# A change to a kernel

A Trainium2 kernel in raw Bass. Each change is traced through the code before it is run; then its result is given, and at the end why.

## The inputs

From the reference program:

~~~python
kernel_name = 'mk_audio_tower_d2_tok_aud1d768_r4_a55e33'
~~~

The reference program's inputs, by name, type and shape:

~~~text
x: float32 [32, 40000]
L0_tok_mel_filters: float32 [40, 51]
L0_tok_dct: float32 [13, 40]
L0_tok_w_proj: float32 [13, 192]
L0_tok_b_proj: float32 [192]
L0_attn_proj_w: float32 [192, 192]
L0_attn_proj_b: float32 [192]
L0_ffn_router_w: float32 [8, 192]
L0_ffn_router_b: float32 [8]
L0_ffn_expert_w: float32 [8, 192, 192]
L0_ffn_expert_b: float32 [8, 192]
L1_attn_Wk: float32 [192, 192]
L1_attn_Wq: float32 [192, 192]
L1_attn_Wv: float32 [192, 192]
L1_ffn_enc_w: float32 [192, 64]
L1_ffn_enc_b: float32 [64]
L1_ffn_sw_w: float32 [64, 8]
L1_ffn_sw_b: float32 [8]
L1_ffn_w1: float32 [8, 192, 64]
L1_ffn_b1: float32 [8, 64]
L1_ffn_w2: float32 [8, 64, 192]
L1_ffn_b2: float32 [8, 192]
~~~

## The kernel

This version passes the check below. Parts that the changes do not touch are left out, as marked.

~~~python
from contextlib import ExitStack
import concourse.bass as bass
from concourse import mybir
# ... lines 4 to 10 stand in the diff
FRAME, HOP = 100, 160
TOKENS = 1 + (AUDIO - FRAME) // HOP
T = TOKENS // 2
BINS = FRAME // 2 + 1
MEL, MFCC = 40, 13
C = 192
CH = C // 2
QUERIES = 64
# ... lines 19 to 24 stand in the diff
FIRST_LOOPED = 8
END_LOOPED = CLIPS
def tower(nc, x, dft, ident, iota, expert_rows, mel_w, dct_w, embed_w, attn_w, attn_b,
          router_w, expert_w, wq, wk, wv, enc_w, switch_w, w1, w2, b2, out):
    frames = x.rearrange("b (t p n) -> b p t n", t=2, n=HOP)
    out_tokens = out.rearrange("b (t p) c -> b p t c", t=2)
    with ExitStack() as ctx:
        def sb(name, shape, dt=F32):
            return ctx.enter_context(nc.sbuf_tensor(name, shape, dt))
        def ps(name, shape, dt=F32):
            return ctx.enter_context(nc.psum_tensor(name, shape, dt))
        def sem(name):
            return ctx.enter_context(nc.semaphore(name))
        dft_sb = sb("dft_sb", [FRAME, 2 * BINS])
# ... lines 39 to 62 stand in the diff
        frame_sb = [sb(f"frame_sb{i}", [T, 2, FRAME]) for i in range(2)]
# ... lines 64 to 72 left out
        y0_t = sb("y0_t", [CH, 2, TOKENS])
        probs_b = sb("probs_b", [T, 2, QUERIES])
        rsum_b = sb("rsum_b", [QUERIES, 1])
# ... lines 76 to 82 stand in the diff
        top_exp = sb("top_exp", [T, 2, 8])
        exp_sum = sb("exp_sum", [T, 2])
        denom = sb("denom", [T, 2])
        denom1 = sb("denom1", [T, 2])
# ... lines 87 to 93 left out
        y2 = sb("y2", [T, 2, C])
        y2_sq = sb("y2_sq", [T, 2, C])
        clip_sums = sb("clip_sums", [T, 2, 2])
        clip_moments = sb("clip_moments", [128, 2])
        mean_sq = sb("mean_sq", [128, 1])
# ... lines 99 to 106 stand in the diff
        probs_t = sb("probs_t", [T, 2, TOKENS])
        sum_d = sb("sum_d", [T, 2])
# ... lines 109 to 124 stand in the diff
        bank_a = ps("bank_a", [128, 512])
        bank_b = ps("bank_b", [128, 512])
        bank_c = ps("bank_c", [128, 512])
        bank_d = ps("bank_d", [128, 512])
        bank_d2 = ps("bank_d2", [128, 512])
        bank_e = ps("bank_e", [128, 512])
        bank_x = [ps(f"bank_x{i}", [128, 512]) for i in range(2)]
        def halves(bank, rows, n):
# ... lines 133 to 138 stand in the diff
        s_stored = [sem(f"s_stored{i}") for i in range(2)]
        pe_frames, pe_dft, pe_mel, pe_embed = (sem(n) for n in ("pe_frames", "pe_dft", "pe_mel", "pe_embed"))
        pe_y0t, pe_scores_b, pe_mix_b, pe_proj_b = (sem(n) for n in ("pe_y0t", "pe_scores_b", "pe_mix_b", "pe_proj_b"))
        pe_y1t, pe_router, pe_expert = (sem(n) for n in ("pe_y1t", "pe_router", "pe_expert"))
        pe_clip, pe_y2t, pe_qk, pe_values, pe_scores_d, pe_probs_t, pe_mix_d = (
# ... lines 144 to 155 stand in the diff
        ve_moments = [sem(f"ve_moments{k}") for k in range(4)]
        ve_own = sem("ve_own")
        po_rdev = [sem(f"po_rdev{k}") for k in range(4)]
        po_shift2, po_h1, po_h2, po_clip_rdev, po_own = (
# ... lines 160 to 174 left out
        def settled(eng):
            eng.nop(nofuse=True)
        def old(b, back):
            return not isinstance(b, int) or b >= back
        LOADS_SP = [
            (ident_sb[:, :], ident), (dft_sb[:, :], dft), (mel_sb[:, :], mel_w), (dct_sb[:, :], dct_w),
# ... lines 181 to 203 stand in the diff
                    if old(a, 2):
                        sp.wait_ge(pe_frames, a - 1)
                    src = frames[a] if isinstance(a, int) else frames[bass.ds(a, 1)].rearrange(
# ... lines 207 to 218 left out
        def _(pool):
            pool.memset(log_eps[:, :], 1e-6)
            pool.memset(minus_half[:, :], -0.5)
            pool.memset(mean_w[:, :], 1.0 / (TOKENS * C))
# ... lines 223 to 232 stand in the diff
                pool.wait_ge(ve_moments[k], b + 1)
                settled(pool)
                pool.tensor_scalar(var_eps[k][:, :], moments[k][:, :, 1], EPS, None,
                                   ALU.add).then_inc(po_own, 1)
# ... lines 237 to 239 left out
            def step(j, par, clip):
# ... lines 241 to 250 left out
                if d is not None:
                    pool.wait_ge(ve_clip_var, d + 1)
                    settled(pool)
                    pool.tensor_scalar(clip_var_eps[:, :], clip_var[:, :], EPS, None,
                                       ALU.add).then_inc(po_own, 1)
# ... lines 256 to 262 stand in the diff
                    if old(b, 2):
# ... lines 264 to 282 left out
                if x_ is not None:
# ... lines 284 to 290 left out
                    pool.tensor_tensor(shift2[:, :], moments[2][:, :, 0], rdev[2][:, :],
                                       ALU.mult).then_inc(po_own, 1)
                    own = own + 1
                    pool.wait_ge(po_own, own)
                    settled(pool)
# ... lines 296 to 302 stand in the diff
                return j * total - sum(n * STAGES[s] for s, n in counts)
            run(pool, step)
        @block.scalar
# ... lines 306 to 316 stand in the diff
                    act.wait_ge(pe_frames, a + 1)
                    act.activation(frame_t[:, :], bank_a[0:FRAME, 0:TOKENS], ACT.Copy).then_inc(ac_frame_t, 1)
                if b is not None:
                    act.wait_ge(pe_y0t, b + 1)
                    act.activation(y0_t[:, :, :], halves(bank_b, CH, TOKENS), ACT.Copy).then_inc(ac_y0t, 1)
                if c is not None:
                    act.wait_ge(pe_y1t, c + 1)
# ... lines 324 to 337 stand in the diff
                                   bias=log_eps[0:MEL, :]).then_inc(ac_log, 1)
                if b is not None:
                    act.wait_ge(pe_scores_b, b + 1)
                    act.activation(probs_b[QUERIES:T, 0, :], bank_b[QUERIES:T, 0:QUERIES], ACT.Exp,
# ... lines 342 to 352 stand in the diff
                        act.activation(route_exp[:, t, :], best[:, t, :], ACT.Exp, bias=neg_best[:, t:t + 1],
# ... lines 354 to 362 stand in the diff
                    for t in range(2):
                        act.activation(probs_d[:, t, :], bank_d[0:T, t * TOKENS:(t + 1) * TOKENS], ACT.Exp,
                                       bias=neg_max[:, t:t + 1],
                                       accum_out=sum_d[:, t:t + 1]).then_inc(ac_probs_d, 1)
                if e is not None:
# ... lines 368 to 374 stand in the diff
                    act.wait_ge(po_shift2, x_ + 1)
                    if old(x_, 1):
                        act.wait_ge(pe_y2t, x_)
                    for t in range(2):
                        act.activation(y2[:, t, :], h2[xp][:, t, :], ACT.Identity, scale=rdev[2][:, t:t + 1],
                                       bias=shift2[:, t:t + 1], accum_out=clip_sums[:, t, 0:1])
                        last = act.activation(y2_sq[:, t, :], h2[xp][:, t, :], ACT.Square,
                                              scale=rdev[2][:, t:t + 1], bias=shift2[:, t:t + 1],
                                              accum_out=clip_sums[:, t, 1:2])
                    last.then_inc(ac_y2, 1)
            run(act, step)
        @block.tensor
        def _(pe):
# ... lines 388 to 418 stand in the diff
                cp = par
                if a is not None:
                    half_count = (a // 2 + 1) * 16 if isinstance(a, int) else (a + (2 - par)) * 8
                    pe.wait_ge(s_frames[par], half_count)
# ... lines 423 to 428 left out
                if b is not None:
# ... lines 430 to 432 left out
                    transposes(bank_b, y0[bp]).then_inc(pe_y0t, 1)
                if c is not None:
# ... lines 435 to 446 stand in the diff
                    pe.wait_ge(ac_y2, d + 1)
                    if old(d, 1):
                        pe.wait_ge(ve_h3, d)
                    for t in range(2):
# ... lines 451 to 476 stand in the diff
                    for t in range(2):
                        for k in range(2):
                            last = pe.matmul(bank_b[0:T, t * QUERIES:(t + 1) * QUERIES],
                                             y0_t[:, k, t * T:(t + 1) * T], y0_t[:, k, 0:QUERIES],
                                             start=(k == 0), stop=(k == 1))
# ... lines 482 to 510 stand in the diff
                    pe.wait_ge(ac_log, a + 1)
                    for t in range(2):
                        last = pe.matmul(halves(bank_a, T, C)[:, t, :], log_mel[:, t * T:(t + 1) * T],
                                         embed_sb[:, :], start=True, stop=True)
                    last.then_inc(pe_embed, 1)
# ... lines 516 to 522 stand in the diff
                    for i in range(3):
                        kk = QUERIES + (i == 0)
                        last = pe.matmul(bank_b[0:QUERIES, 0:C], mix_b[0:kk, i:C:3],
# ... lines 526 to 536 stand in the diff
                for g in range(2):
                    if e is not None:
                        if g == 0:
                            pe.wait_ge(ve_hot_t, e + 1)
# ... lines 541 to 543 left out
                            pe.wait_ge(ve_masked, 2 * e + 1)
# ... lines 545 to 559 stand in the diff
                        for k in range(2):
                            for t in range(2):
                                last = pe.transpose(bank_d[0:T, k * TOKENS + t * T:k * TOKENS + (t + 1) * T],
                                                    probs_d[:, t, k * T:(k + 1) * T], ident_sb[0:T, 0:T])
# ... lines 564 to 576 left out
                if e is not None:
                    pe.wait_ge(ve_masked, 2 * e + 2)
                    for t in range(2):
                        for n in range(4):
# ... lines 581 to 587 stand in the diff
            run(pe, step)
        @block.vector
# ... lines 590 to 595 stand in the diff
                dve.wait_ge(ve_own, own + 2)
                if old(b, 1):
                    dve.wait_ge(po_shift2 if k == 2 else po_rdev[k], b)
                settled(dve)
# ... lines 600 to 620 left out
            def step(j, par, clip):
# ... lines 622 to 629 left out
                if d is not None:
# ... lines 631 to 633 left out
                    dve.tensor_tensor(mean_sq[:, :], clip_moments[:, 0:1], clip_moments[:, 0:1],
                                      ALU.mult).then_inc(ve_own, 1)
                    dve.wait_ge(ve_own, own + 2)
                    dve.tensor_tensor(clip_var[:, :], clip_moments[:, 1:2], mean_sq[:, :],
# ... lines 638 to 649 stand in the diff
                    own = own + 4
                    dve.wait_ge(ve_own, own)
                    dve.tensor_tensor(pick_hot[:, :, :, :],
                                      iota_sb[0:T, :].unsqueeze(1).unsqueeze(1).to_broadcast([T, 2, 2, EXPERTS]),
# ... lines 654 to 656 left out
                if e is not None:
# ... lines 658 to 661 left out
                    dve.wait_ge(ve_own, own + 2)
                    dve.tensor_scalar(neg_best[:, :], best[:, :, 0], -1.0, None, ALU.mult).then_inc(ve_best, 1)
                    for t in range(2):
                        dve.max_index(best_at[:, t, :], best[:, t, :],
# ... lines 666 to 688 stand in the diff
                    dve.tensor_tensor(pick_w[:, :, :], top_exp[:, :, 0:2],
                                      rdenom[:, :].unsqueeze(2).to_broadcast([T, 2, 2]),
                                      ALU.mult).then_inc(ve_own, 1)
                    dve.wait_ge(ve_own, own + 4)
# ... lines 693 to 699 left out
                if b is not None:
                    dve.wait_ge(pe_mix_b, b + 1)
                    dve.reciprocal(rsum_b[:, :], bank_b[0:QUERIES, C:C + 1]).then_inc(ve_own, 1)
                    own = own + 1
                    dve.wait_ge(ve_own, own)
                    dve.tensor_scalar(mix_b[0:QUERIES, :], bank_b[0:QUERIES, 0:C], rsum_b[:, :], None,
# ... lines 706 to 713 stand in the diff
# ... lines 714 to 716 left out
                    dve.tensor_copy(h0[par][:, :, :], halves(bank_a, T, C)).then_inc(ve_h0, 1)
# ... lines 718 to 807 left out
    def rows(*parts):
        return np.concatenate([np.atleast_2d(p) for p in parts], axis=0)
# ... lines 810 to 851 left out
~~~

## The check

Each version is built for the chip and then run in the instruction-level simulator with its race detector on. The run must end, and the outputs must be finite and agree with the reference within bounds. A version can fail by a data race, a semaphore race, a deadlock, NaN or inf, wrong values, a read of memory that it has not written, or a refusal by the build. The simulator fills memory that was never written with NaN and refuses most reads of bytes that still belong to an earlier tile.

## Change 1, to the kernel above

~~~diff
--- before.py
+++ after.py
@@ -4,7 +4,7 @@
 ALU = mybir.AluOpType
 ACT = mybir.ActivationFunctionType
 F32 = mybir.dt.float32
-BF16 = mybir.dt.bfloat16
+F16 = mybir.dt.float16
 U32 = mybir.dt.uint32
 AX_X = mybir.AxisListType.X
 CLIPS, AUDIO = 32, 40000
@@ -19,6 +19,13 @@
 EXPERTS = 8
 HID = 64
 EPS = 1e-5
+KA = 128
+KB = C - KA
+BIAS_H, BIAS_L = 64, 96
+KG = BIAS_L + 1
+EXPERT_SCALE = 64.0
+HIDDEN_SCALE = 16.0
+VALUE_SCALE = 64.0
 PAIR = 2 * C
 STAGES = {"A": 0, "B": 1, "C": 2, "X": 3, "D": 4, "E": 5, "store": 6}
 LAST = STAGES["store"]
@@ -39,24 +46,33 @@
         ident_sb = sb("ident_sb", [128, 128])
         iota_sb = sb("iota_sb", [128, EXPERTS])
         rows_f = sb("rows_f", [EXPERTS, EXPERTS * HID])
-        rows_b = sb("rows_b", [EXPERTS, EXPERTS * HID], BF16)
+        rows_h = sb("rows_h", [EXPERTS, EXPERTS * HID], F16)
         mel_sb = sb("mel_sb", [2 * BINS, MEL])
         dct_sb = sb("dct_sb", [MFCC + 1, MEL + 1])
         embed_in = sb("embed_in", [MFCC + 1, C])
         embed_sb = sb("embed_sb", [MEL + 1, C])
         attn_sb = sb("attn_sb", [QUERIES + 1, 3, C])
-        router_sb = sb("router_sb", [CH + 1, 2, EXPERTS])
-        expert_sb = sb("expert_sb", [CH + 1, 2, EXPERTS * C])
+        router_f = sb("router_f", [128, 3, EXPERTS])
+        router_h = sb("router_h", [128, 4, EXPERTS], F16)
+        expert_f = sb("expert_f", [128, 3, EXPERTS * C])
+        expert_h = sb("expert_h", [128, 4, EXPERTS * C], F16)
+        w1_f = sb("w1_f", [128, 3, EXPERTS * HID])
+        w1_h = sb("w1_h", [128, 4, EXPERTS * HID], F16)
+        wv_f = sb("wv_f", [128, 2, C])
+        wv_h = sb("wv_h", [128, 4, C], F16)
+        qk_f = sb("qk_f", [128, 2, 256])
+        qk_h = sb("qk_h", [128, 4, 256], F16)
+        switch_f = sb("switch_f", [128, 3, EXPERTS])
+        switch_h = sb("switch_h", [128, 4, EXPERTS], F16)
         wq_sb = sb("wq_sb", [CH, 2, C])
         wk_sb = sb("wk_sb", [CH, 2, C])
-        qk_sb = sb("qk_sb", [CH, 2, C])
-        wv_sb = sb("wv_sb", [CH, 2, C])
         enc_sb = sb("enc_sb", [HID + 1, C + 1])
         switch_in = sb("switch_in", [HID + 1, EXPERTS])
-        switch_sb = sb("switch_sb", [CH + 1, 2, EXPERTS])
-        w1_sb = sb("w1_sb", [CH + 1, 2, EXPERTS * HID])
         w2_sb = sb("w2_sb", [128, 4, C])
-        b2_sb = sb("b2_sb", [EXPERTS, C])
+        b2_f = sb("b2_f", [72, C])
+        b2_part = [sb(f"b2_part{i}", [72, C], F16) for i in range(3)]
+        b2_rest = [sb(f"b2_rest{i}", [72, C]) for i in range(2)]
+        b2_h = sb("b2_h", [72, C], F16)
         mean_w = sb("mean_w", [T, 128])
         log_eps = sb("log_eps", [128, 1])
         minus_half = sb("minus_half", [128, 2])
@@ -76,7 +92,8 @@
         mix_b = sb("mix_b", [QUERIES + 1, C])
         h1 = [sb(f"h1_{i}", [T, 2, C]) for i in range(2)]
         y1 = sb("y1", [T, 2, C])
-        y1_t = [sb(f"y1_t{i}", [CH + 1, 2, TOKENS]) for i in range(2)]
+        y1_s = [sb(f"y1_s{i}", [128, 3, TOKENS], F16) for i in range(2)]
+        y1_g = [sb(f"y1_g{i}", [128, TOKENS], F16) for i in range(2)]
         top = sb("top", [T, 2, 8])
         top_at = sb("top_at", [T, 2, 8], U32)
         neg_top = sb("neg_top", [T, 2])
@@ -99,8 +116,12 @@
         clip_var = sb("clip_var", [128, 1])
         clip_var_eps = sb("clip_var_eps", [128, 1])
         clip_rdev = sb("clip_rdev", [128, 1])
-        xn_t = sb("xn_t", [CH, 2, TOKENS])
-        qk_t = sb("qk_t", [CH, 2, TOKENS])
+        clip_mean = sb("clip_mean", [128, 1])
+        clip_shift = sb("clip_shift", [128, 1])
+        xn = sb("xn", [T, 2, C])
+        xn_s = sb("xn_s", [128, 3, TOKENS], F16)
+        qk_th = sb("qk_th", [128, 2, TOKENS], F16)
+        qk_tl = sb("qk_tl", [128, 2, TOKENS], F16)
         values = sb("values", [T, 2, C])
         neg_max = sb("neg_max", [T, 2])
         probs_d = sb("probs_d", [T, 2, TOKENS])
@@ -109,16 +130,16 @@
         rsum_d = sb("rsum_d", [T, 2])
         h3 = [sb(f"h3_{i}", [T, 2, C]) for i in range(2)]
         y3 = sb("y3", [T, 2, C])
-        y3_t = sb("y3_t", [CH + 1, 2, TOKENS])
+        y3_s = sb("y3_s", [128, 3, TOKENS], F16)
+        y3_g = sb("y3_g", [128, TOKENS], F16)
         best = sb("best", [T, 2, 8])
         best_at = sb("best_at", [T, 2, 8], U32)
         neg_best = sb("neg_best", [T, 2])
         route_exp = sb("route_exp", [T, 2, 8])
         route_sum = sb("route_sum", [T, 2])
         route_prob = sb("route_prob", [T, 2])
-        hot = sb("hot", [T, 2, EXPERTS])
-        hot_t = sb("hot_t", [EXPERTS, TOKENS])
-        hot_tb = sb("hot_tb", [EXPERTS, TOKENS], BF16)
+        hot = sb("hot", [T, 2, 96])
+        hot_t = sb("hot_t", [72, TOKENS], F16)
         act_h = sb("act_h", [128, 4, TOKENS])
         act_m = sb("act_m", [128, 4, TOKENS])
         out_sb = [sb(f"out_sb{i}", [T, 2, C]) for i in range(2)]
@@ -133,6 +154,10 @@
             return bank[0:rows, 0:2 * n].rearrange("p (t n) -> p t n", t=2)
         s_load = sem("s_load")
         s_ones = sem("s_ones")
+        s_high = sem("s_high")
+        s_split = sem("s_split")
+        s_b2 = sem("s_b2")
+        s_zero = sem("s_zero")
         s_fold = sem("s_fold")
         s_folded = sem("s_folded")
         s_frames = [sem(f"s_frames{i}") for i in range(2)]
@@ -144,12 +169,13 @@
             sem(n) for n in ("pe_clip", "pe_y2t", "pe_qk", "pe_values", "pe_scores_d", "pe_probs_t", "pe_mix_d"))
         pe_y3t, pe_switch, pe_hot_t, pe_mask, pe_hidden, pe_out = (
             sem(n) for n in ("pe_y3t", "pe_switch", "pe_hot_t", "pe_mask", "pe_hidden", "pe_out"))
-        ac_frame_t, ac_power, ac_log, ac_y0t, ac_probs_b, ac_y1t, ac_top_exp = (
-            sem(n) for n in ("ac_frame_t", "ac_power", "ac_log", "ac_y0t", "ac_probs_b", "ac_y1t", "ac_top_exp"))
-        ac_sums, ac_y2, ac_qk, ac_values, ac_probs_d, ac_y3t, ac_route_exp, ac_gelu = (
-            sem(n) for n in ("ac_sums", "ac_y2", "ac_qk", "ac_values", "ac_probs_d", "ac_y3t", "ac_route_exp", "ac_gelu"))
+        ac_frame_t, ac_power, ac_log, ac_y0t, ac_probs_b, ac_y1g, ac_top_exp = (
+            sem(n) for n in ("ac_frame_t", "ac_power", "ac_log", "ac_y0t", "ac_probs_b", "ac_y1g", "ac_top_exp"))
+        ac_y2, ac_xn, ac_xnt, ac_qk, ac_values, ac_probs_d, ac_y3g, ac_route_exp, ac_gelu = (
+            sem(n) for n in ("ac_y2", "ac_xn", "ac_xnt", "ac_qk", "ac_values", "ac_probs_d", "ac_y3g", "ac_route_exp", "ac_gelu"))
         ve_h0, ve_y0, ve_mix_b, ve_h1, ve_y1, ve_top, ve_mix_w, ve_pair, ve_combined = (
             sem(n) for n in ("ve_h0", "ve_y0", "ve_mix_b", "ve_h1", "ve_y1", "ve_top", "ve_mix_w", "ve_pair", "ve_combined"))
+        ve_y1s, ve_y3s, ve_qk = (sem(n) for n in ("ve_y1s", "ve_y3s", "ve_qk"))
         ve_clip_var, ve_xnt, ve_max_d, ve_probs_t, ve_h3, ve_y3, ve_best, ve_hot, ve_hot_t, ve_masked, ve_out = (
             sem(n) for n in ("ve_clip_var", "ve_xnt", "ve_max_d", "ve_probs_t", "ve_h3", "ve_y3", "ve_best", "ve_hot",
                              "ve_hot_t", "ve_masked", "ve_out"))
@@ -181,23 +207,28 @@
             (embed_in[:, :], embed_w), (iota_sb[:, :], iota), (rows_f[:, :], expert_rows),
             (attn_sb[0:QUERIES, :, :], attn_w.rearrange("(a q) o -> q a o", q=QUERIES)),
             (attn_sb[QUERIES:QUERIES + 1, 0, :], attn_b),
-            (router_sb[:, 0, :], router_w[0:CH + 1, :]),
-            (router_sb[:, 1, :], router_w[CH:C + 1, :]),
-            (enc_sb[:, :], enc_w), (switch_in[:, :], switch_w), (b2_sb[:, :], b2),
-            (expert_sb[0:CH, 0, :], expert_w[0:CH, :]),
-            (expert_sb[:, 1, :], expert_w[CH:C + 1, :]),
+            (enc_sb[:, :], enc_w), (switch_in[:, :], switch_w),
             (wq_sb[:, :, :], wq.rearrange("(t p) n -> p t n", t=2)),
             (wk_sb[:, :, :], wk.rearrange("(t p) n -> p t n", t=2)),
-            (wv_sb[:, :, :], wv.rearrange("(t p) n -> p t n", t=2)),
-            (w1_sb[0:CH, 0, :], w1[0:CH, :]),
-            (w1_sb[:, 1, :], w1[CH:C + 1, :]),
             (w2_sb[:, :, :], w2.rearrange("(t p) n -> p t n", t=4)),
         ]
+        for dst, src in ((router_f, router_w), (wv_f, wv), (w1_f, w1), (expert_f, expert_w)):
+            LOADS_SP += [(dst[:, 0, :], src[0:KA, :]), (dst[0:KB, 1, :], src[KA:C, :]),
+                         (dst[KB:128, 1, :], src[KA:C, :])]
+            if src.shape[0] > C:
+                LOADS_SP += [(dst[p:p + 1, 2, :], src[C:C + 1, :]) for p in (BIAS_H, BIAS_L)]
+        B2_LOADS = [(b2_f[p:p + EXPERTS, :], b2) for p in (0, 32, 64)]
         LOADED = 16 * len(LOADS_SP)
+        SPLITS = [(router_f, router_h, EXPERT_SCALE, True), (wv_f, wv_h, VALUE_SCALE, False),
+                  (w1_f, w1_h, HIDDEN_SCALE, True), (expert_f, expert_h, EXPERT_SCALE, True),
+                  (qk_f, qk_h, 1.0, False), (switch_f, switch_h, 1.0, True)]
         @block.sync
         def _(sp):
             for dst, src in LOADS_SP:
                 sp.dma_start(dst, src).then_inc(s_load, 16)
+            sp.wait_ge(s_zero, 1)
+            for dst, src in B2_LOADS:
+                sp.dma_start(dst, src).then_inc(s_b2, 16)
             def step(j, par, clip):
                 a, e = clip("A"), clip("store")
                 if a is not None:
@@ -223,10 +254,15 @@
             pool.memset(log_mel[:, :], 1.0)
             pool.memset(mix_b[:, :], 1.0)
             pool.memset(probs_b[:, :, :], 0.0)
-            pool.memset(y3_t[:, :, :], 1.0)
+            pool.memset(b2_f[:, :], 0.0).then_inc(s_zero, 1)
+            pool.memset(b2_h[:, :], 0.0)
+            pool.memset(hot[:, :, :], 0.0)
+            for parts in (router_h, expert_h, w1_h, switch_h):
+                pool.memset(parts[:, 3, :], 0.0)
             for i in range(2):
-                pool.memset(y1_t[i][:, :, :], 1.0)
                 pool.memset(y0[i][:, :, :], 1.0)
+            for g in (y1_g[0], y1_g[1], y3_g):
+                pool.memset(g[:, :], 0.0)
             pool.memset(neg_top[:, :], 0.0).then_inc(s_ones, 1)
             pool.wait_ge(s_ones, 1)
             def layernorm(k, b):
@@ -256,7 +292,16 @@
                     own = own + 1
                     pool.wait_ge(po_own, own)
                     pool.tensor_tensor(clip_rdev[:, :], clip_var_eps[:, :], minus_half[:, 0:1],
-                                       ALU.pow).then_inc(po_clip_rdev, 1)
+                                       ALU.pow).then_inc(po_own, 1)
+                    own = own + 1
+                    pool.wait_ge(po_own, own)
+                    pool.tensor_tensor(clip_mean[:, :], clip_moments[:, 0:1], clip_rdev[:, :],
+                                       ALU.mult).then_inc(po_own, 1)
+                    own = own + 1
+                    pool.wait_ge(po_own, own)
+                    settled(pool)
+                    pool.tensor_scalar(clip_shift[:, :], clip_mean[:, :], -1.0, None,
+                                       ALU.mult).then_inc(po_clip_rdev, 1)
                 if b is not None:
                     bp = (par + STAGES["B"]) % 2
                     pool.wait_ge(ve_y0, b + 1)
@@ -296,7 +341,7 @@
                     pool.tensor_scalar(shift2[:, :], shift2[:, :], -1.0, None,
                                        ALU.mult).then_inc(po_shift2, 1)
             def pool_own_before(clip, j):
-                counts = [("A", 1), ("B", 1), ("D", 2), ("X", 2)]
+                counts = [("A", 1), ("B", 1), ("D", 4), ("X", 2)]
                 if isinstance(j, int):
                     return sum(n * min(max(j - STAGES[s], 0), CLIPS) for s, n in counts)
                 total = sum(n for _, n in counts)
@@ -306,11 +351,25 @@
         def _(act):
             act.wait_ge(s_load, LOADED)
             act.wait_ge(s_ones, 1)
-            act.activation(rows_b[:, :], rows_f[:, :], ACT.Copy).then_inc(s_folded, 1)
+            act.activation(rows_h[:, :], rows_f[:, :], ACT.Copy).then_inc(s_folded, 1)
             act.wait_ge(s_fold, 1)
             act.activation(embed_sb[:, :], bank_a[0:MEL + 1, 0:C], ACT.Copy).then_inc(s_folded, 1)
-            act.activation(qk_sb[:, :, :], halves(bank_b, CH, C), ACT.Copy).then_inc(s_folded, 1)
-            act.activation(switch_sb[:, :, :], halves(bank_c, CH + 1, EXPERTS), ACT.Copy).then_inc(s_folded, 1)
+            for n, bank in ((0, bank_b), (1, bank_d)):
+                act.activation(qk_f[:, n, 0:C], bank[:, 0:C], ACT.Copy)
+                act.activation(qk_f[:, n, C:256], bank[:, KA:C], ACT.Copy).then_inc(s_folded, 1)
+            act.activation(switch_f[:, 0, :], bank_c[:, 0:EXPERTS], ACT.Copy)
+            act.activation(switch_f[:, 1, :], bank_c[:, EXPERTS:2 * EXPERTS], ACT.Copy)
+            for p in (BIAS_H, BIAS_L):
+                last = act.activation(switch_f[p:p + 1, 2, :], bank_e[p:p + 1, 0:EXPERTS], ACT.Copy)
+            last.then_inc(s_folded, 1)
+            act.wait_ge(s_folded, 5)
+            for full, parts, scale, bias in SPLITS:
+                act.activation(parts[:, 0, :], full[:, 0, :], ACT.Copy, scale=scale)
+                last = act.activation(parts[:, 2, :], full[:, 1, :], ACT.Copy, scale=scale)
+                if bias:
+                    for p in (BIAS_H, BIAS_L):
+                        last = act.activation(parts[p:p + 1, 3, :], full[p:p + 1, 2, :], ACT.Copy, scale=scale)
+                last.then_inc(s_high, 1)
             def step(j, par, clip):
                 a, b, c, x_, d, e = (clip(s) for s in "ABCXDE")
                 if a is not None:
@@ -324,14 +383,22 @@
                     if old(c, 2):
                         act.wait_ge(pe_expert, 8 * (c - 1))
                     cp = (par + STAGES["C"]) % 2
-                    act.activation(y1_t[cp][0:CH, :, :], halves(bank_c, CH, TOKENS),
-                                   ACT.Copy).then_inc(ac_y1t, 1)
+                    act.activation(y1_s[cp][:, 0:2, :], halves(bank_c, 128, TOKENS), ACT.Copy)
+                    act.activation(y1_g[cp][0:KB, :], bank_c[KB:128, TOKENS:2 * TOKENS],
+                                   ACT.Copy).then_inc(ac_y1g, 1)
                 if e is not None:
                     act.wait_ge(pe_y3t, e + 1)
-                    act.activation(y3_t[0:CH, :, :], halves(bank_e, CH, TOKENS), ACT.Copy).then_inc(ac_y3t, 1)
+                    act.activation(y3_s[:, 0:2, :], halves(bank_e, 128, TOKENS), ACT.Copy)
+                    act.activation(y3_g[0:KB, :], bank_e[KB:128, TOKENS:2 * TOKENS], ACT.Copy).then_inc(ac_y3g, 1)
                 if a is not None:
                     act.wait_ge(pe_dft, a + 1)
                     act.activation(power[:, :], bank_a[0:2 * BINS, 0:TOKENS], ACT.Square).then_inc(ac_power, 1)
+                if d is not None:
+                    act.wait_ge(po_clip_rdev, d + 1)
+                    for t in range(2):
+                        last = act.activation(xn[:, t, :], y2[:, t, :], ACT.Identity, scale=clip_rdev[0:T, :],
+                                              bias=clip_shift[0:T, :])
+                    last.then_inc(ac_xn, 1)
                 if a is not None:
                     act.wait_ge(pe_mel, a + 1)
                     act.activation(log_mel[0:MEL, :], bank_a[0:MEL, 0:TOKENS], ACT.Ln,
@@ -342,11 +409,14 @@
                                    scale=0.25)
                     act.activation(probs_b[:, 1, :], bank_b[0:T, QUERIES:2 * QUERIES], ACT.Exp,
                                    scale=0.25).then_inc(ac_probs_b, 1)
+                if d is not None:
+                    act.wait_ge(pe_y2t, d + 1)
+                    act.activation(xn_s[:, 0:2, :], halves(bank_d, 128, TOKENS), ACT.Copy).then_inc(ac_xnt, 1)
                 if c is not None:
                     act.wait_ge(ve_top, c + 1)
                     for t in range(2):
                         act.activation(top_exp[:, t, :], top[:, t, :], ACT.Exp, bias=neg_top[:, t:t + 1],
-                                       accum_out=exp_sum[:, t:t + 1]).then_inc(ac_top_exp, 1)
+                                       scale=1.0 / EXPERT_SCALE, accum_out=exp_sum[:, t:t + 1]).then_inc(ac_top_exp, 1)
                 if e is not None:
                     act.wait_ge(ve_best, e + 1)
                     for t in range(2):
@@ -354,9 +424,10 @@
                                        accum_out=route_sum[:, t:t + 1]).then_inc(ac_route_exp, 1)
                 if d is not None:
                     act.wait_ge(pe_qk, d + 1)
-                    act.activation(qk_t[:, :, :], halves(bank_d, CH, TOKENS), ACT.Copy).then_inc(ac_qk, 1)
+                    act.activation(qk_th[:, :, :], halves(bank_d, 128, TOKENS), ACT.Copy).then_inc(ac_qk, 1)
                     act.wait_ge(pe_values, d + 1)
-                    act.activation(values[:, :, :], halves(bank_d2, T, C), ACT.Copy).then_inc(ac_values, 1)
+                    act.activation(values[:, :, :], halves(bank_d2, T, C), ACT.Copy,
+                                   scale=1.0 / VALUE_SCALE).then_inc(ac_values, 1)
                     act.wait_ge(ve_max_d, d + 1)
                     if old(d, 1):
                         act.wait_ge(ve_h3, d)
@@ -368,7 +439,7 @@
                     for g in range(2):
                         act.wait_ge(pe_hidden, 2 * e + g + 1)
                         act.activation(act_h[:, 2 * g:2 * g + 2, :], halves(bank_c, 128, TOKENS),
-                                       ACT.Gelu).then_inc(ac_gelu, 1)
+                                       ACT.Gelu, scale=1.0 / HIDDEN_SCALE).then_inc(ac_gelu, 1)
                 if x_ is not None:
                     xp = (par + STAGES["X"]) % 2
                     act.wait_ge(ve_combined, 8 * x_ + 8)
@@ -388,31 +459,59 @@
             pe.wait_ge(s_load, LOADED)
             pe.wait_ge(s_ones, 1)
             pe.matmul(bank_a[0:MEL + 1, 0:C], dct_sb[:, :], embed_in[:, :], start=True, stop=True)
-            for m in range(2):
-                for k in range(2):
-                    pe.matmul(halves(bank_b, CH, C)[:, m, :], wq_sb[:, k, m * CH:(m + 1) * CH], wk_sb[:, k, :],
-                              start=(k == 0), stop=(k == 1))
-            pe.matmul(bank_c[0:CH + 1, 0:EXPERTS], enc_sb[:, 0:CH + 1], switch_in[:, :], start=True, stop=True)
-            pe.matmul(bank_c[0:CH + 1, EXPERTS:2 * EXPERTS], enc_sb[:, CH:C + 1], switch_in[:, :],
-                      start=True, stop=True).then_inc(s_fold, 1)
-            pe.wait_ge(s_folded, 4)
+            for bank, m0, m1 in ((bank_b, 0, KA), (bank_d, KA, C)):
+                for p in range(0, 128, m1 - m0):
+                    for k in range(2):
+                        pe.matmul(bank[p:p + m1 - m0, 0:C], wq_sb[:, k, m0:m1], wk_sb[:, k, :],
+                                  start=(k == 0), stop=(k == 1))
+            pe.matmul(bank_c[:, 0:EXPERTS], enc_sb[:, 0:KA], switch_in[:, :], start=True, stop=True)
+            for p in (0, KB):
+                pe.matmul(bank_c[p:p + KB, EXPERTS:2 * EXPERTS], enc_sb[:, KA:C], switch_in[:, :],
+                          start=True, stop=True)
+            last = pe.matmul(bank_e[:, 0:EXPERTS], enc_sb[:, C:C + 1].to_broadcast([HID + 1, 128]),
+                             switch_in[:, :], start=True, stop=True)
+            last.then_inc(s_fold, 1)
+            pe.wait_ge(s_folded, 5)
+            pe.wait_ge(s_split, len(SPLITS) + 1)
+            def passes(act_s, act_g, parts, cols, toks):
+                high, mixed, low = (act_s[:, n, toks] for n in range(3))
+                if act_g is None:
+                    last_act, kg = act_s[KB:128, 1, toks], slice(KB, 128)
+                else:
+                    last_act, kg = act_g[0:KG, toks], slice(0, KG)
+                return [(high, parts[:, 0, cols]), (high, parts[:, 1, cols]), (low, parts[:, 0, cols]),
+                        (mixed, parts[:, 2, cols]), (last_act, parts[kg, 3, cols])]
+            def token_major(out_ap, *operands):
+                five = passes(*operands)
+                for n, (a_, w_) in enumerate(five):
+                    last = pe.matmul(out_ap, a_, w_, start=(n == 0), stop=(n == len(five) - 1))
+                return last
+            def feature_major(out_ap, *operands):
+                five = passes(*operands)
+                for n, (a_, w_) in enumerate(five):
+                    last = pe.matmul(out_ap, w_, a_, start=(n == 0), stop=(n == len(five) - 1))
+                return last
+            def half(t):
+                return slice(t * T, (t + 1) * T)
+            def split_transposes(bank, src):
+                for t in range(2):
+                    pe.transpose(bank[:, t * T:(t + 1) * T], src[:, t, 0:KA], ident_sb[0:T, 0:T])
+                for t in range(2):
+                    last = pe.transpose(bank[:, TOKENS + t * T:TOKENS + (t + 1) * T],
+                                        src[:, t, KB:C], ident_sb[0:T, 0:T])
+                return last
             def transposes(bank, src):
                 for k in range(2):
                     for t in range(2):
                         last = pe.transpose(bank[0:CH, k * TOKENS + t * T:k * TOKENS + (t + 1) * T],
                                             src[:, t, k * CH:(k + 1) * CH], ident_sb[0:T, 0:T])
                 return last
-            def rows(half):
-                return CH + half
             def experts(x_, xp, g):
                 t, pair = g // 4, g % 4
                 if g >= 2 or old(x_, 1):
                     pe.wait_ge(ve_combined, 8 * x_ + g - 1)
-                for k in range(2):
-                    last = pe.matmul(bank_x[g % 2][0:T, 0:PAIR], y1_t[xp][0:rows(k), k, t * T:(t + 1) * T],
-                                     expert_sb[0:rows(k), k, pair * PAIR:(pair + 1) * PAIR],
-                                     start=(k == 0), stop=(k == 1))
-                last.then_inc(pe_expert, 1)
+                token_major(bank_x[g % 2][0:T, 0:PAIR], y1_s[xp], y1_g[xp], expert_h,
+                            slice(pair * PAIR, (pair + 1) * PAIR), half(t)).then_inc(pe_expert, 1)
             def step(j, par, clip):
                 a, b, c, x_, d, e = (clip(s) for s in "ABCXDE")
                 bp, xp, ep = ((par + STAGES[s]) % 2 for s in "BXE")
@@ -435,12 +534,12 @@
                     pe.wait_ge(ve_y1, c + 1)
                     if e is not None and old(e, 1):
                         pe.wait_ge(ac_gelu, 2 * e)
-                    transposes(bank_c, y1).then_inc(pe_y1t, 1)
+                    split_transposes(bank_c, y1).then_inc(pe_y1t, 1)
                 if e is not None:
                     pe.wait_ge(ve_y3, e + 1)
                     if old(e, 1):
                         pe.wait_ge(ve_out, e)
-                    transposes(bank_e, y3).then_inc(pe_y3t, 1)
+                    split_transposes(bank_e, y3).then_inc(pe_y3t, 1)
                 if x_ is not None:
                     experts(x_, xp, 0)
                 if d is not None:
@@ -451,26 +550,21 @@
                         last = pe.matmul(bank_d2[:, 0:2], mean_w[:, :], clip_sums[:, t, :],
                                          start=(t == 0), stop=(t == 1))
                     last.then_inc(pe_clip, 1)
-                    transposes(bank_d, y2).then_inc(pe_y2t, 1)
                 if a is not None:
                     pe.wait_ge(ac_frame_t, a + 1)
                     pe.matmul(bank_a[0:2 * BINS, 0:TOKENS], dft_sb[:, :], frame_t[:, :],
                               start=True, stop=True).then_inc(pe_dft, 1)
                 if c is not None:
-                    pe.wait_ge(ac_y1t, c + 1)
-                    for t in range(2):
-                        for k in range(2):
-                            last = pe.matmul(bank_c[0:T, t * EXPERTS:(t + 1) * EXPERTS],
-                                             y1_t[cp][0:rows(k), k, t * T:(t + 1) * T],
-                                             router_sb[0:rows(k), k, :], start=(k == 0), stop=(k == 1))
+                    pe.wait_ge(ve_y1s, c + 1)
+                    for t in range(2):
+                        last = token_major(bank_c[0:T, t * EXPERTS:(t + 1) * EXPERTS], y1_s[cp], y1_g[cp],
+                                           router_h, slice(0, EXPERTS), half(t))
                     last.then_inc(pe_router, 1)
                 if e is not None:
-                    pe.wait_ge(ac_y3t, e + 1)
-                    for t in range(2):
-                        for k in range(2):
-                            last = pe.matmul(bank_e[0:T, t * EXPERTS:(t + 1) * EXPERTS],
-                                             y3_t[0:rows(k), k, t * T:(t + 1) * T],
-                                             switch_sb[0:rows(k), k, :], start=(k == 0), stop=(k == 1))
+                    pe.wait_ge(ve_y3s, e + 1)
+                    for t in range(2):
+                        last = token_major(bank_e[0:T, t * EXPERTS:(t + 1) * EXPERTS], y3_s, y3_g,
+                                           switch_h, slice(0, EXPERTS), half(t))
                     last.then_inc(pe_switch, 1)
                 if b is not None:
                     pe.wait_ge(ac_y0t, b + 1)
@@ -482,29 +576,29 @@
                     last.then_inc(pe_scores_b, 1)
                 if x_ is not None:
                     experts(x_, xp, 1)
+                if d is not None:
+                    pe.wait_ge(ac_xn, d + 1)
+                    split_transposes(bank_d, xn).then_inc(pe_y2t, 1)
                 if a is not None:
                     pe.wait_ge(ac_power, a + 1)
                     pe.matmul(bank_a[0:MEL, 0:TOKENS], mel_sb[:, :], power[:, :],
                               start=True, stop=True).then_inc(pe_mel, 1)
-                if d is not None:
-                    pe.wait_ge(ve_xnt, d + 1)
-                    for m in range(2):
-                        for k in range(2):
-                            last = pe.matmul(halves(bank_d, CH, TOKENS)[:, m, :],
-                                             qk_sb[:, k, m * CH:(m + 1) * CH], xn_t[:, k, :],
-                                             start=(k == 0), stop=(k == 1))
-                    last.then_inc(pe_qk, 1)
-                    for t in range(2):
-                        for k in range(2):
-                            last = pe.matmul(halves(bank_d2, T, C)[:, t, :], xn_t[:, k, t * T:(t + 1) * T],
-                                             wv_sb[:, k, :], start=(k == 0), stop=(k == 1))
-                    last.then_inc(pe_values, 1)
                 if b is not None:
                     pe.wait_ge(ac_probs_b, b + 1)
                     for t in range(2):
                         last = pe.matmul(bank_b[0:QUERIES, 0:C + 1], probs_b[:, t, :], y0[bp][:, t, :],
                                          start=(t == 0), stop=(t == 1))
                     last.then_inc(pe_mix_b, 1)
+                if d is not None:
+                    pe.wait_ge(ve_xnt, d + 1)
+                    for m in range(2):
+                        last = feature_major(halves(bank_d, 128, TOKENS)[:, m, :], xn_s, None, qk_h,
+                                             slice(m * 128, (m + 1) * 128), slice(0, TOKENS))
+                    last.then_inc(pe_qk, 1)
+                    for t in range(2):
+                        last = token_major(halves(bank_d2, T, C)[:, t, :], xn_s, None, wv_h,
+                                           slice(0, C), half(t))
+                    last.then_inc(pe_values, 1)
                 if x_ is not None:
                     experts(x_, xp, 2)
                 if a is not None:
@@ -516,7 +610,7 @@
                 if e is not None:
                     pe.wait_ge(ve_hot, e + 1)
                     for t in range(2):
-                        last = pe.transpose(bank_e[0:EXPERTS, t * T:(t + 1) * T], hot[:, t, :], ident_sb[0:T, 0:T])
+                        last = pe.transpose(bank_e[0:72, t * T:(t + 1) * T], hot[:, t, 0:72], ident_sb[0:T, 0:T])
                     last.then_inc(pe_hot_t, 1)
                 if b is not None:
                     pe.wait_ge(ve_mix_b, b + 1)
@@ -526,11 +620,14 @@
                                          attn_sb[0:kk, i, :], start=(i == 0), stop=(i == 2))
                     last.then_inc(pe_proj_b, 1)
                 if d is not None:
-                    pe.wait_ge(ac_qk, d + 1)
-                    for t in range(2):
-                        for k in range(2):
-                            last = pe.matmul(halves(bank_d, T, TOKENS)[:, t, :], qk_t[:, k, t * T:(t + 1) * T],
-                                             xn_t[:, k, :], start=(k == 0), stop=(k == 1))
+                    pe.wait_ge(ve_qk, d + 1)
+                    for t in range(2):
+                        five = [(qk_th[:, 0, half(t)], xn_s[:, 0, :]), (qk_th[:, 0, half(t)], xn_s[:, 2, :]),
+                                (qk_tl[:, 0, half(t)], xn_s[:, 0, :]), (qk_th[:, 1, half(t)], xn_s[:, 1, :]),
+                                (qk_tl[KB:128, 1, half(t)], xn_s[KB:128, 1, :])]
+                        for n, (q_, k_) in enumerate(five):
+                            last = pe.matmul(halves(bank_d, T, TOKENS)[:, t, :], q_, k_,
+                                             start=(n == 0), stop=(n == len(five) - 1))
                     last.then_inc(pe_scores_d, 1)
                 if x_ is not None:
                     experts(x_, xp, 3)
@@ -545,15 +642,13 @@
                         for m in range(2):
                             n = 2 * g + m
                             last = pe.matmul(halves(bank_e, 128, TOKENS)[:, m, :],
-                                             rows_b[:, n * 128:(n + 1) * 128], hot_tb[:, :],
+                                             rows_h[:, n * 128:(n + 1) * 128], hot_t[0:EXPERTS, :],
                                              start=True, stop=True)
                         last.then_inc(pe_mask, 1)
                         for m in range(2):
                             n = 2 * g + m
-                            for k in range(2):
-                                last = pe.matmul(halves(bank_c, 128, TOKENS)[:, m, :],
-                                                 w1_sb[0:rows(k), k, n * 128:(n + 1) * 128],
-                                                 y3_t[0:rows(k), k, :], start=(k == 0), stop=(k == 1))
+                            last = feature_major(halves(bank_c, 128, TOKENS)[:, m, :], y3_s, y3_g, w1_h,
+                                                 slice(n * 128, (n + 1) * 128), slice(0, TOKENS))
                         last.then_inc(pe_hidden, 1)
                     if g == 0 and d is not None:
                         pe.wait_ge(ac_probs_d, 2 * d + 2)
@@ -581,7 +676,7 @@
                             pe.matmul(halves(bank_e, T, C)[:, t, :], act_m[:, n, t * T:(t + 1) * T],
                                       w2_sb[:, n, :], start=(n == 0), stop=False)
                         last = pe.matmul(halves(bank_e, T, C)[:, t, :], hot_t[:, t * T:(t + 1) * T],
-                                         b2_sb[:, :], start=False, stop=True)
+                                         b2_h[:, :], start=False, stop=True)
                     last.then_inc(pe_out, 1)
                 if x_ is not None:
                     experts(x_, xp, 7)
@@ -590,6 +685,37 @@
         def _(dve):
             dve.wait_ge(s_load, LOADED)
             dve.wait_ge(s_ones, 1)
+            for g in (y1_g[0], y1_g[1], y3_g):
+                dve.memset(g[BIAS_H:BIAS_H + 1, :], 1.0)
+                dve.memset(g[BIAS_L:BIAS_L + 1, :], 1.0)
+            for n, (full, parts, scale, bias) in enumerate(SPLITS):
+                dve.wait_ge(s_high, n + 1)
+                dve.scalar_tensor_tensor(parts[:, 1, :], full[:, 0, :], scale, parts[:, 0, :],
+                                         ALU.mult, ALU.subtract)
+                low = slice(0, KB) if bias else slice(KB, 128)
+                last = dve.scalar_tensor_tensor(parts[low, 3, :], full[low, 1, :], scale, parts[low, 2, :],
+                                                ALU.mult, ALU.subtract)
+                if bias:
+                    row = slice(BIAS_L, BIAS_L + 1)
+                    last = dve.scalar_tensor_tensor(parts[row, 3, :], full[row, 2, :], scale, parts[row, 3, :],
+                                                    ALU.mult, ALU.subtract)
+                last.then_inc(s_split, 1)
+            dve.wait_ge(s_b2, 16 * len(B2_LOADS))
+            left = b2_f
+            for i in range(3):
+                dve.tensor_copy(b2_part[i][:, :], left[:, :]).then_inc(s_b2, 1)
+                dve.wait_ge(s_b2, 16 * len(B2_LOADS) + 2 * i + 1)
+                last = dve.tensor_copy(b2_h[32 * i:32 * i + EXPERTS, :], b2_part[i][32 * i:32 * i + EXPERTS, :])
+                if i < 2:
+                    dve.tensor_tensor(b2_rest[i][:, :], left[:, :], b2_part[i][:, :],
+                                      ALU.subtract).then_inc(s_b2, 1)
+                    dve.wait_ge(s_b2, 16 * len(B2_LOADS) + 2 * i + 2)
+                    left = b2_rest[i]
+            last.then_inc(s_split, 1)
+            def low_parts(bank, parts):
+                dve.tensor_tensor(parts[:, 2, :], bank[:, 0:TOKENS], parts[:, 0, :], ALU.subtract)
+                return dve.tensor_tensor(parts[0:KB, 1, :], bank[KB:128, TOKENS:2 * TOKENS],
+                                         parts[KB:128, 1, :], ALU.subtract)
             def statistics(k, src, b, own):
                 for t in range(2):
                     dve.bn_stats(stats[k][:, t, :], src[:, t, :]).then_inc(ve_own, 1)
@@ -638,12 +764,19 @@
                                       ALU.subtract).then_inc(ve_clip_var, 1)
                     own = own + 2
                 if c is not None:
+                    dve.wait_ge(ac_y1g, c + 1)
+                    low_parts(bank_c, y1_s[par]).then_inc(ve_y1s, 1)
+                if e is not None:
+                    dve.wait_ge(ac_y3g, e + 1)
+                    low_parts(bank_e, y3_s).then_inc(ve_y3s, 1)
+                if c is not None:
                     dve.wait_ge(pe_router, c + 1)
                     settled(dve)
                     for t in range(2):
                         dve.max(top[:, t, :], bank_c[0:T, t * EXPERTS:(t + 1) * EXPERTS]).then_inc(ve_own, 1)
                     dve.wait_ge(ve_own, own + 2)
-                    dve.tensor_scalar(neg_top[:, :], top[:, :, 0], -1.0, None, ALU.mult).then_inc(ve_top, 1)
+                    dve.tensor_scalar(neg_top[:, :], top[:, :, 0], -1.0 / EXPERT_SCALE, None,
+                                      ALU.mult).then_inc(ve_top, 1)
                     for t in range(2):
                         dve.max_index(top_at[:, t, :], top[:, t, :],
                                       bank_c[0:T, t * EXPERTS:(t + 1) * EXPERTS]).then_inc(ve_own, 1)
@@ -666,23 +799,22 @@
                                       bank_e[0:T, t * EXPERTS:(t + 1) * EXPERTS]).then_inc(ve_own, 1)
                     own = own + 4
                     dve.wait_ge(ve_own, own)
-                    dve.tensor_tensor(hot[:, :, :],
-                                      iota_sb[0:T, :].unsqueeze(1).to_broadcast([T, 2, EXPERTS]),
-                                      best_at[:, :, 0:1].to_broadcast([T, 2, EXPERTS]),
+                    dve.tensor_tensor(hot[:, :, :].rearrange("p t (i n) -> p t i n", i=3)[:, :, :, 0:EXPERTS],
+                                      iota_sb[0:T, :].unsqueeze(1).unsqueeze(1).to_broadcast([T, 2, 3, EXPERTS]),
+                                      best_at[:, :, 0:1].unsqueeze(3).to_broadcast([T, 2, 3, EXPERTS]),
                                       ALU.is_equal).then_inc(ve_hot, 1)
                 if x_ is not None:
                     combine(x_, xp, 1)
                 if d is not None:
-                    dve.wait_ge(pe_y2t, d + 1)
-                    dve.wait_ge(po_clip_rdev, d + 1)
-                    dve.tensor_scalar(xn_t[:, :, :], halves(bank_d, CH, TOKENS), clip_moments[0:CH, 0:1],
-                                      clip_rdev[0:CH, 0:1], ALU.subtract, ALU.mult).then_inc(ve_xnt, 1)
+                    dve.wait_ge(ac_xnt, d + 1)
+                    low_parts(bank_d, xn_s).then_inc(ve_xnt, 1)
                 if c is not None:
                     dve.wait_ge(ac_top_exp, 2 * c + 2)
                     dve.scalar_tensor_tensor(denom[:, :], exp_sum[:, :], 1e-9, top_exp[:, :, 1],
                                              ALU.mult, ALU.add).then_inc(ve_own, 1)
                     dve.wait_ge(ve_own, own + 1)
-                    dve.tensor_tensor(denom1[:, :], denom[:, :], top_exp[:, :, 0], ALU.add).then_inc(ve_own, 1)
+                    dve.tensor_scalar(denom1[:, :], denom[:, :], 1.0, EXPERT_SCALE, ALU.add,
+                                      ALU.mult).then_inc(ve_own, 1)
                     dve.wait_ge(ve_own, own + 2)
                     dve.reciprocal(rdenom[:, :], denom1[:, :]).then_inc(ve_own, 1)
                     dve.wait_ge(ve_own, own + 3)
@@ -706,8 +838,11 @@
                                       ALU.mult).then_inc(ve_mix_b, 1)
                 if e is not None:
                     dve.wait_ge(pe_hot_t, e + 1)
-                    dve.tensor_copy(hot_tb[:, :], bank_e[0:EXPERTS, 0:TOKENS])
-                    dve.tensor_copy(hot_t[:, :], bank_e[0:EXPERTS, 0:TOKENS]).then_inc(ve_hot_t, 1)
+                    dve.tensor_copy(hot_t[:, :], bank_e[0:72, 0:TOKENS]).then_inc(ve_hot_t, 1)
+                if d is not None:
+                    dve.wait_ge(ac_qk, d + 1)
+                    dve.tensor_tensor(qk_tl[:, :, :], halves(bank_d, 128, TOKENS), qk_th[:, :, :],
+                                      ALU.subtract).then_inc(ve_qk, 1)
                 if x_ is not None:
                     combine(x_, xp, 2)
                 if a is not None:
~~~

### Trace

**Step 1. The diff, hunk by hunk.**
- Constants: BF16 becomes F16; KA=128, KB=64, bias rows 64 and 96, KG=97, scales 64/16/64.
- Buffers: fp32 `*_f` and fp16 `*_h` weight pairs, `b2_*`, `y1_s/y1_g`, `xn`, `xn_s`, `qk_th/qk_tl`, `y3_s/y3_g`, wider `hot`, fp16 `hot_t`.
- Semaphores: `s_high`, `s_split`, `s_b2`, `s_zero`, `ac_y1g`, `ac_xn`, `ac_xnt`, `ac_y3g`, `ve_y1s`, `ve_y3s`, `ve_qk`; some old names go.
- Loads: duplicated row blocks; `B2_LOADS` behind `s_zero`.
- Pool: new memsets; `clip_mean`, `clip_shift`; the D count goes 2 to 4.
- ACT: fold copies, high parts, `xn`, fp16 copies, changed scales.
- PE: folds into banks b, c, d, e; five-pass matmuls; the xn transpose moves later.
- DVE: low parts, b2 splitting, three-fold one-hot, scaled denominator.

**Step 2. Setup semaphores.** `s_folded` gets 1 (rows_h), 1 (embed_sb), 2 (qk_f, two trips), 1 (switch_f) = 5. PE and ACT both wait for 5, so ACT's reads of its own `qk_f` and `switch_f` are ordered. `s_high` reaches 6, and DVE trip n waits n+1. `s_split` gets 6 from SPLITS plus 1 after b2 = 7; PE waits `len(SPLITS) + 1` = 7. The counts agree.

**Step 3. s_b2, incremented by both DMA and DVE.** Can a wait pass on the wrong increments? Three DMAs give 48, and DVE's first wait is 48, the full count of all three. Its own increments come only afterwards: 49 and 50 on trip 0, 51 and 52 on trip 1, 53 on trip 2. The waits are 49, 50, 51, 52, 53. The DMA page of the Trainium skill says only a full count shows that data landed; no partial count is used. `b2_f` is zeroed before `sp.wait_ge(s_zero, 1)` releases the loads, so rows 8 to 31 and 40 to 63 are zero, not unwritten.

**Step 4. Is every weight byte written?** `dst[:, 0, :]` fills 128 rows; `dst[0:KB, 1, :]` and `dst[KB:128, 1, :]` fill plane 1. Plane 2 is written only at rows 64 and 96, and only those are read. `parts[:, 3, :]` is zeroed by Pool for the four biased weights; ACT then writes rows 64 and 96, and DVE writes 0:64 and row 96. For wv and qk, DVE writes 64:128, and PE reads `slice(KB, 128)` only. `qk_f[:, n, 0:C]` and `C:256` cover all 256 columns. Bank d receives rows 128..191 at p=0 and p=64, so all 128 partitions exist. Bank e holds the bias row on every partition because its stationary operand is broadcast to 128. No unwritten read remains.

**Step 5. Does the algebra cover every product?** `split_transposes` puts features 0..127 in columns 0:250 and features 64..191 in columns 250:500 (TOKENS=250, T=125; 500 of 512 columns). After `low_parts`, plane 1 holds low(128..191) on partitions 0..63 and high(128..191) on 64..127. Multiplied by `parts[:, 2]`, which duplicates those rows, this gives low·Wh + high·Wh. The fifth pass gives high·Wl plus bias high at row 64 and bias low at row 96, where `g` is 1.0. Passes one to three cover features 0..127. Only low·low is missing, around 2^-22. In the d-scores, the fourth entry gives qh·xl and qh·xh for 128..191, and the fifth gives ql·xh. Complete.

**Step 6. Scales.** Router logits carry 64; `scale=1.0 / EXPERT_SCALE` and `-1.0 / EXPERT_SCALE` undo it. The leading exponential is exp(0)=1, so `(denom + 1)·64` replaces the old sum, and its 64 cancels the experts' 64. Gelu uses 1/16 and values use 1/64. Layernorm over 192 features bounds y near 14, so fp16 does not overflow. Switch and qk at scale 1 have subnormal low parts, with an absolute error near 3e-8; a flipped near-tie is possible but unlikely.

**Step 7. Pool count.** Printed D increments of `po_own` were one against a constant of 2; is 4 wrong? `layernorm` also increments once, and with k = 0..3 over A, B, X, D the old counts 1, 1, 2, 2 fit. Two increments are added (pow and clip_mean), so 4 fits. `settled(pool)` precedes the new `tensor_scalar`.

**Step 8. clip_moments is now read by Pool: can DVE overwrite it early?** DVE's d+1 write comes after it waited `ac_xnt` for d, which follows `pe_y2t`, `ac_xn`, then `po_clip_rdev`, on the op after clip_mean. Ordered. ACT's y2 rewrite follows its own xn read and still waits on `pe_y2t`.

**Step 9. PSUM hand-offs.** Bank c: PE transposes, ACT copies twice, DVE waits `ac_y1g`, PE's router waits `ve_y1s`. Bank e repeats this through `ac_y3g` and `ve_y3s`. Bank d: `ac_xn`, `pe_y2t`, `ac_xnt`, `ve_xnt`, `pe_qk`, `ac_qk`, `ve_qk`, then scores. No two engines hold one bank unordered, which the PSUM page of the Trainium skill requires. ACT and DVE queues are FIFO, so the increment on the last of a pair covers the first.

**Step 10. Buffer reuse.** `y1_s[cp]` waits `pe_expert` at 8(c−1), all experts of c−2. For c=2 that is 8; for c=31 it is 240. DVE's `y1_s[par]` agrees, as STAGES["C"] is even. `xn_s` and `qk_th` are rewritten after ACT waited `ve_max_d`, which follows the scores. `y3_s` is rewritten after `pe_hidden` reached 2e+2. `hot_t` is rewritten after a later `pe_hot_t`, which follows the previous output matmuls on PE.

**Step 11. Deadlock in a middle step, all stages live.** PE: clip, dft, router (`ve_y1s`), switch (`ve_y3s`), scores, experts 1, xn transposes (`ac_xn`), mel, mix, qk (`ve_xnt`), values, experts 2, embed, hot, proj, scores_d (`ve_qk`). DVE does both low parts before waiting on `pe_router`, so PE is not held. ACT reaches xn after power, which needs only dft, issued earlier. ACT's log wait on mel follows xn, and mel follows the xn transposes: no loop. ACT's top_exp and route_exp need `ve_top` and `ve_best`, which DVE issues before `ac_xnt`. DVE waits `pe_mix_b` and `pe_hot_t` before `ac_qk`; PE issues both without `ve_qk`. No cycle in the printed order.

**Step 12. Legality.** `low_parts` has one PSUM and one SBUF input, both at partition 64 for the shifted half. STT inputs share start partitions. Matmuls on rows 64:128 start both operands at 64. The one-hot has three free dimensions, as does the existing `pick_hot`. Growth is roughly 40 KiB, mostly expert and w1 copies; the total cannot be formed from printed lines.

**Step 13. Weighing.** No fault is found. The riskiest new access is DVE's second read of bank c in `low_parts` before the router overwrites it; `pe.wait_ge(ve_y1s, c + 1)` closes it. Remaining doubt is in the shared `s_b2`, fp16 near-ties and unseen lines. The forecast is a pass.

Verdict before the run: it passes the check (chance of passing: 77 in 100).

### Result

The version passed the check.

## Why change 1 passed

A near version failed with a data race:

~~~text
RaceCondition: Serialization hazard (Pool instruction with Q7 core 4 writing SBUF partitions 64-79 then Pool instruction with Q7 core 0 writing SBUF partitions 64-79): the earlier instruction is Pool instruction #13 and engine Pool is only synchronized with Pool instructions through #4 when the current instruction issues; two Q7 cores both reading, or both writing, the same 16 SBUF partitions at the same time can corrupt data and hang the Pool engine (seen on trn2 hardware). Make the Pool engine wait for the earlier instruction's completion before it issues the current one.
Earlier instruction:
I-171 :  PL Memset out=[dt.float32@hot_set:[[192, 125], [1, 192]]] mode=Const constant=0 
[cut]
~~~

From that version to this one (the hunks that bear on the fault; 5 others are left out):

~~~diff
--- before.py
+++ after.py
@@ -260,11 +259,9 @@
             pool.memset(hot[:, :, :], 0.0)
             for parts in (router_h, expert_h, w1_h, switch_h):
-                pool.memset(parts[64:128, 3, :], 0.0)
+                pool.memset(parts[:, 3, :], 0.0)
             for i in range(2):
                 pool.memset(y0[i][:, :, :], 1.0)
             for g in (y1_g[0], y1_g[1], y3_g):
                 pool.memset(g[:, :], 0.0)
-                pool.memset(g[BIAS_H:BIAS_H + 1, :], 1.0)
-                pool.memset(g[BIAS_L:BIAS_L + 1, :], 1.0)
             pool.memset(neg_top[:, :], 0.0).then_inc(s_ones, 1)
             pool.wait_ge(s_ones, 1)
@@ -691,4 +686,7 @@
             dve.wait_ge(s_load, LOADED)
             dve.wait_ge(s_ones, 1)
+            for g in (y1_g[0], y1_g[1], y3_g):
+                dve.memset(g[BIAS_H:BIAS_H + 1, :], 1.0)
+                dve.memset(g[BIAS_L:BIAS_L + 1, :], 1.0)
             for n, (full, parts, scale, bias) in enumerate(SPLITS):
                 dve.wait_ge(s_high, n + 1)
~~~

The rule comes from the message: two Q7 cores must not write the same 16 SBUF partitions unless Pool has waited in between. Cores are counted from the operand's start partition. The GPSIMD page of the Trainium skill agrees that consecutive Pool instructions are no barrier between cores.

The place that could most easily have broken is the run of setup memsets, which has no wait until `pool.wait_ge(s_ones, 1)`. The near version's message names `hot_set`, the memset of `hot`. That operand starts at partition 0, so core 4 writes 64-79. The later instruction's text is cut. It is likely `pool.memset(parts[64:128, 3, :], 0.0)`, which followed directly and whose start at 64 gives core 0 the same 64-79. That the tensors differ does not help.

The passing version writes `pool.memset(parts[:, 3, :], 0.0)`, so each partition keeps its core. The bias-row memsets at 64 and 96 carried the same risk (not run alone). They are now `dve.memset(g[BIAS_H:BIAS_H + 1, :], 1.0)` and its `BIAS_L` twin, behind `dve.wait_ge(s_ones, 1)`, so they also follow Pool's zeroing of `g`. Every Pool memset printed in the setup starts at partition 0.

On a chip. No chip run of this version is shown, and a pass in the simulator leaves that open.

The trace in hindsight. The forecast was right, though the trace never examined the real risk. Step 4 decided most: it showed that `parts[:, 3, :]` is zeroed whole, but asked only whether bytes are written, not which Q7 core writes them.

Step 12 is false: "roughly 40 KiB". Summing the printed shapes per partition gives about 32 KiB more. Expert buffers add 18,432 bytes and w1 buffers 6,144, as part of that.

Step 7 rests on calls to `layernorm` that are left out, and steps 8 and 9 partly on left-out reads and writes of `clip_moments` and `bank_d2`. The pass settles, for the simulator, the doubts over `s_b2`, fp16 near-ties and space.

To carry over. When a change adds back-to-back Pool memsets with no wait between them, compare the start partitions of their operands: a start at 64 after a start at 0 that reaches partition 64 puts two Q7 cores on the same 16 partitions, even in different tensors.
